# A change to a kernel

A Trainium2 kernel in Tile for eight cores. Each change is traced through the code before it is run; then its result is given, and at the end why.

## The inputs

From the reference program:

~~~python
kernel_name = 'mk_adaln_ffn_d1_seqx_r8_a5725b'
~~~

The reference program's inputs, by name, type and shape, before any split over the cores:

~~~text
x: bfloat16 [32, 128, 128]
cond_1024: bfloat16 [32, 128]
L0_cond_Wx: bfloat16 [128, 512]
L0_cond_Wh: bfloat16 [128, 512]
L0_cond_b: bfloat16 [512]
L0_ffn_norm_weight: bfloat16 [128]
L0_ffn_router_w: bfloat16 [8, 128]
L0_ffn_sw1: bfloat16 [128, 512]
L0_ffn_sb1: bfloat16 [512]
L0_ffn_sw2: bfloat16 [512, 128]
L0_ffn_sb2: bfloat16 [128]
L0_ffn_ew1: bfloat16 [8, 128, 512]
L0_ffn_eb1: bfloat16 [8, 512]
L0_ffn_ew2: bfloat16 [8, 512, 128]
L0_ffn_eb2: bfloat16 [8, 128]
~~~

## The kernel

This version passes the check below.

~~~python
import numpy as np
import concourse.bass as bass
from concourse import mybir
from concourse.masks import make_identity
from concourse.libnrt import PhysicalAddress, get_dma_mask_from_physical, logical_to_physical_core_id
ACT = mybir.ActivationFunctionType
ALU = mybir.AluOpType
F32, BF16, F16, I32 = mybir.dt.float32, mybir.dt.bfloat16, mybir.dt.float16, mybir.dt.int32
B, T = 4, 128
K = 8
HB = 4
TOL = 2.0 ** -9
E, H, D, C = 8, 512, 128, 4
BOTH_ACT = (1, 3, 6)
R2 = 32 + E + 1
WARM, SPIN, KEEP = 13, 44, 44
class Op:
    def __init__(self, prio, cost, emit, deps=(), take=(), give=(), after=0, order=()):
        (self.eng, self.cost), = cost.items()
        self.prio, self.emit, self.deps, self.order = prio, emit, list(deps), list(order)
        self.take, self.give, self.after = take, give, after
LAT = {"DVE": {"DVE": 127, "ACT": 128, "PE": 176, "Pool": 155}, "ACT": {"DVE": 152, "ACT": 140, "PE": 176, "Pool": 155},
       "PE": {"DVE": 196, "ACT": 197, "PE": 0, "Pool": 200}, "Pool": {"DVE": 150, "ACT": 150, "PE": 150, "Pool": 100}}
def arrange(ops, slots):
    free, slots, end, todo, t, out, back = {}, dict(slots), {}, sorted(ops, key=lambda o: o.prio), 0, [], []
    while todo:
        for rel in [r for r in back if r[0] <= t]:
            back.remove(rel)
            slots[rel[1]] += 1
        nxt, pick = [r[0] for r in back], None
        for op in todo:
            if any(d not in end for d in op.deps) or any(d not in end for d in op.order):
                continue
            at = max([op.after, free.get(op.eng, 0)] + [end[d] + LAT[d.eng][op.eng] for d in op.deps])
            if at > t:
                nxt.append(at)
            elif all(slots[p] >= 1 for p in op.take):
                pick = op
                break
        if pick is None:
            t = min(n for n in nxt if n > t)
            continue
        for p in pick.take:
            slots[p] -= 1
        end[pick] = free[pick.eng] = t + pick.cost
        for p in pick.give:
            back.append((end[pick] + 180, p))
        out.append(pick)
        todo.remove(pick)
    return out
def input_shard_spec():
    cores = ("core_a", "core_b", "hbm")
    return {"x": (cores, None, None), "cond_1024": (cores, None)}
def kernel(tc, ins, outs):
    nc = tc.nc
    x, out = ins["x"], outs[0]
    pe, act, dve, pool, sp = nc.tensor, nc.scalar, nc.vector, nc.gpsimd, nc.sync
    with tc.sbuf_pool(name="const", bufs=1) as cp, \
            tc.sbuf_pool(name="work", bufs=2) as wp, \
            tc.sbuf_pool(name="h1p", bufs=HB) as hp, \
            tc.psum_pool(name="pb", bufs=6) as pb, \
            tc.psum_pool(name="pm", bufs=2) as pm:
        act.preload_act_table_set("sigmoid_and_others")
        xr = cp.tile([128, 2, 2, D], BF16, name="xr")
        xf = x[:, :, :].flatten().rearrange("(a p f) -> p a f", a=2, p=128)
        sp.dma_start(out=xr[:].rearrange("p a j d -> p a (j d)"), in_=xf)
        wx = cp.tile([128, 512], BF16, name="wx")
        sp.dma_start(out=wx[:], in_=ins["L0_cond_Wx"][:, :])
        wh = cp.tile([128, 512], BF16, name="wh")
        sp.dma_start(out=wh[:], in_=ins["L0_cond_Wh"][:, :])
        brow = cp.tile([128, 128], BF16, name="brow")
        sel = cp.tile([128, 4, T], BF16, name="sel_t")
        zero = cp.tile([128, 128], BF16, name="zero")
        pool.memset(zero[:], 0.0)
        pool.memset(brow[:], 0.0)
        pool.memset(sel[:], 0.0)
        for r, slot in enumerate((0, 1, 3, 2)):
            pool.memset(sel[32 * r:32 * r + 1, slot, :], 2.0 if slot == 2 else 1.0)
        act.dma_start(out=brow[0:128:32, :], in_=ins["L0_cond_b"][:].rearrange("(g d) -> g d", g=4))
        cond = cp.tile([128, B], BF16, name="cond")
        act.dma_start(out=cond[:], in_=ins["cond_1024"][:, :].rearrange("b d -> d b"))
        ident = cp.tile([128, 128], BF16, name="identity")
        make_identity(nc, ident[:])
        w1 = cp.tile([128, E + 1, H], BF16, name="w1")
        sp.dma_start(out=w1[:, 0:E, :], in_=ins["L0_ffn_ew1"][:, :, :].rearrange("e d h -> d e h"))
        sp.dma_start(out=w1[:, E, :], in_=ins["L0_ffn_sw1"][:, :])
        w2 = cp.tile([128, E + 1, C, D], BF16, name="w2")
        sp.dma_start(out=w2[:, 0:E], in_=ins["L0_ffn_ew2"][:, :, :].rearrange("e (p c) o -> p e c o", c=C))
        sp.dma_start(out=w2[:, E], in_=ins["L0_ffn_sw2"][:, :].rearrange("(p c) o -> p c o", c=C))
        b1b = cp.tile([128, E + 1, C], BF16, name="b1b")
        sp.dma_start(out=b1b[:, 0:E], in_=ins["L0_ffn_eb1"][:, :].rearrange("e (p c) -> p e c", c=C))
        sp.dma_start(out=b1b[:, E], in_=ins["L0_ffn_sb1"][:].rearrange("(p c) -> p c", c=C))
        b2 = cp.tile([R2, D], BF16, name="b2")
        pool.memset(b2[:], 0.0)
        for at in (0, 32):
            sp.dma_start(out=b2[at:at + E, :], in_=ins["L0_ffn_eb2"][:, :])
            sp.dma_start(out=b2[at + E:at + E + 1, :], in_=ins["L0_ffn_sb2"][:].rearrange("(a o) -> a o", a=1))
        rw = cp.tile([E, D], BF16, name="rw")
        sp.dma_start(out=rw[:], in_=ins["L0_ffn_router_w"][:, :])
        nwb = cp.tile([128, 1], BF16, name="nwb")
        sp.dma_start(out=nwb[:], in_=ins["L0_ffn_norm_weight"][:].rearrange("(p a) -> p a", a=1))
        wxg = cp.tile([128, 128], BF16, name="wxg")
        whg = cp.tile([128, 128], BF16, name="whg")
        whn = cp.tile([128, 512], BF16, name="whn")
        wxs = [wx[:, 0:128], wx[:, 128:256], wxg[:], wx[:, 256:384]]
        whs = [wh[:, 0:128], wh[:, 128:256], whg[:], wh[:, 256:384]]
        whm = [whn[:, 0:128], whn[:, 128:256], whn[:, 384:512], whn[:, 256:384]]
        xT = cp.tile([128, B, T], BF16, name="xT")
        hs = [cp.tile([128, B, T + 1], F16, name=f"hs{u}") for u in range(2)]
        pool.memset(hs[0][:], 0.0)
        bank = [pb.tile([128, 4, T], F32, name="bank", tag="z") for b in range(B)]
        spare = pb.tile([128, 128], F32, name="spare", tag="z")
        def spin():
            pe.matmul(spare[:], zero[:], zero[:], start=True, stop=True, skip_group_check=True)
        def bias(b):
            pe.matmul(bank[b][:], brow[:], sel[:], start=True, stop=False, skip_group_check=True)
        with tc.manual_schedule(engines={mybir.EngineType.PE, mybir.EngineType.DVE}):
            for n in range(WARM):
                spin()
            for a in range(2):
                xps = pm.tile([128, 2, 128], BF16, name="xps", tag="m")
                for j in range(2):
                    pe.transpose(xps[:, j, :], xr[:, a, j, :], ident[:])
                dst = xT[:, 2 * a:2 * a + 2, :].rearrange("d b (q j) -> d j (b q)", j=2)
                if a == 0:
                    dve.tensor_copy(dst, xps[:])
                else:
                    act.copy(dst, xps[:])
            bias(0)
            dve.tensor_scalar(wxg[:], wx[:, 384:512], 2.0, None, ALU.mult)
            dve.tensor_copy(hs[0][:, :, 0], cond[:])
            dve.tensor_scalar(whg[:], wh[:, 384:512], 2.0, None, ALU.mult)
            for b in range(B):
                for g in (0, 1, 3, 2):
                    pe.matmul(bank[b][:, g, :], wxs[g], xT[:, b, :], start=False, stop=False, skip_group_check=True)
                for g, w in ((0, whs[0]), (1, whs[1]), (3, whs[3]), (2, wh[:, 384:512]), (2, wh[:, 384:512])):
                    pe.matmul(bank[b][:, g, 0:1], w, hs[0][:, b, 0:1], start=False, stop=True, skip_group_check=True)
                if b < B - 1:
                    bias(b + 1)
            dve.tensor_scalar(whn[:, 0:384], wh[:, 0:384], -1.0, None, ALU.mult)
            dve.tensor_scalar(whn[:, 384:512], wh[:, 384:512], -2.0, None, ALU.mult)
        pool.tensor_copy(hs[1][:, :, 0], hs[0][:, :, 0])
        def sweep_ops(k, b, prio, prev):
            old, new = hs[k % 2], hs[(k + 1) % 2]
            bk, dt, q = bank[b], F16, {}
            def gates():
                q["gt"] = wp.tile([128, 4, T], dt, name=f"gt{b}", tag=f"gt{b}{dt}")
                act.activation(q["gt"][:], bk[:], ACT.Sigmoid)
            def take_old():
                n = 1 if k == 0 else T
                for g in range(4):
                    pe.matmul(bk[:, g, 0:n], whm[g], old[:, b, 0:n], start=False, stop=True, skip_group_check=True)
            def inp():
                q["u"] = wp.tile([128, T], F32, name=f"u{b}")
                dve.scalar_tensor_tensor(q["u"][:], q["gt"][:, 2, :], 0.5, q["gt"][:, 0, :], ALU.subtract, ALU.mult)
            def cell():
                q["cc"] = wp.tile([128, T], F32, name=f"cc{b}")
                dve.tensor_tensor_scan(q["cc"][:], q["gt"][:, 1, :], q["u"][:], 0.0, ALU.mult, ALU.add)
            def tanh():
                q["th"] = wp.tile([128, T], dt, name=f"th{b}", tag=f"th{b}{dt}")
                act.activation(q["th"][:], q["cc"][:], ACT.Tanh, scale=2.0)
            def hid():
                dve.tensor_tensor(new[:, b, 1:T + 1], q["gt"][:, 3, :], q["th"][:], ALU.mult)
            def add_new():
                for g in range(4):
                    pe.matmul(bk[:, g, :], whs[g], new[:, b, 0:T], start=False, stop=True, skip_group_check=True)
            last = k + 1 == K
            o1 = Op(prio, {"ACT": 478}, gates, prev, give=("z",) if last else (), after=0 if k or b == 0 else 420 + 560 * b)
            o2 = Op(prio, {"DVE": 202}, inp, [o1])
            o3 = Op(prio, {"DVE": 316}, cell, [o2])
            o4 = Op(prio, {"ACT": 200}, tanh, [o3])
            o5 = Op(prio, {"DVE": 135}, hid, [o4])
            if last and b == 1:
                idle = [Op(99, {"PE": 66}, spin, [o5], give=("z",) if n + 1 == KEEP else ()) for n in range(KEEP)]
                for p, n in zip(idle, idle[1:]):
                    n.deps.append(p)
                return [o1, o2, o3, o4, o5] + idle, [o5]
            if last:
                return [o1, o2, o3, o4, o5], [o5]
            o6 = Op(prio, {"PE": 110 if k == 0 else 270}, take_old, [o1])
            o7 = Op(prio, {"PE": 270}, add_new, [o5, o6])
            return [o1, o2, o6, o3, o4, o5, o7], [o7]
        hfin, hlast = hs[K % 2], hs[(K - 1) % 2]
        rT = cp.tile([128, E], BF16, name="rT")
        b1 = cp.tile([128, E + 1, C], F32, name="b1")
        pool.tensor_copy(b1[:], b1b[:])
        nb1 = cp.tile([128, E + 1, C], F32, name="nb1")
        pool.tensor_scalar(nb1[:], b1b[:], -1.0, None, ALU.mult)
        b1z = cp.tile([128, E + 1, 2, 64], BF16, name="b1z")
        pool.memset(b1z[:], 0.0)
        for e in range(E + 1):
            if e not in BOTH_ACT:
                pool.tensor_copy(b1z[:, e, :, e:e + 33:32], b1b[:, e, 2:4].unsqueeze(2).broadcast_to([128, 2, 2]))
        b2s = cp.tile([R2, D], F32, name="b2s")
        b2w = cp.tile([128, D], BF16, name="b2w")
        pool.memset(b2w[:], 0.0)
        wides = [cp.tile([128, 2, 128], BF16, name=f"wide{a}") for a in range(2)]
        wide = []
        for a in range(2):
            pool.memset(wides[a][:], 0.0)
            wide.append(wides[a][:, :, 0:64].rearrange("p j (a b) -> p j a b", a=2))
            pool.memset(wide[a][:, :, :, E:E + 1], 1.0)
        def bias_ops(prio, after):
            q = {}
            def f_mm():
                q["c"] = pm.tile([R2, D], F32, name="corr", tag="m")
                todo = [(e, c) for e in range(E + 1) for c in range(2) if e not in BOTH_ACT]
                for e, c in todo:
                    pe.matmul(q["c"][:], b1z[:, e, c, 0:R2], w2[:, e, 2 + c, :], start=(e, c) == todo[0],
                              stop=(e, c) == todo[-1])
            def f_sum():
                dve.tensor_tensor(b2s[:], q["c"][:], b2[:], ALU.add)
            def f_hi():
                dve.tensor_copy(b2w[0:R2], b2s[:])
            def f_lo():
                dve.tensor_tensor(b2w[32:R2], b2s[32:R2], b2w[32:R2], ALU.subtract)
            def f_rps():
                q["r"] = pm.tile([128, E], BF16, name="rps", tag="m")
                pe.transpose(q["r"][:], rw[:], ident[0:E, 0:E])
            def f_rT():
                dve.tensor_copy(rT[:], q["r"][:])
            r = Op(prio, {"PE": 10}, f_rps, take=("m",), after=after)
            r2 = Op(prio, {"DVE": 70}, f_rT, [r], give=("m",))
            a = Op(prio, {"PE": 800}, f_mm, take=("m",), after=after)
            b = Op(prio, {"DVE": 200}, f_sum, [a], give=("m",))
            c = Op(prio, {"DVE": 130}, f_hi, [b])
            return [r, r2, a, b, c, Op(prio, {"DVE": 200}, f_lo, [c])]
        nws = cp.tile([128, 1], F32, name="nws")
        pool.tensor_scalar(nws[:], nwb[:], float(np.sqrt(128.0)), None, ALU.mult)
        ones = cp.tile([128, 128], BF16, name="ones")
        pool.memset(ones[:], 1.0)
        mhalf = cp.tile([128, 2], F32, name="mhalf")
        pool.memset(mhalf[:], -0.5)
        ones16 = cp.tile([128, 1], F16, name="ones16")
        pool.memset(ones16[:], 1.0)
        W = [2 * D + 2, 2 * D]
        flat = [cp.tile([128, W[a]], BF16, name=f"res{a}") for a in range(2)]
        res = [flat[a][:, 0:2 * D].rearrange("p (j d) -> p j d", j=2) for a in range(2)]
        every = [cp.tile([128, 8, W[a]], BF16, name=f"every{a}") for a in range(2)]
        pool.memset(flat[0][:, 2 * D:], 0.0)
        for a in range(2):
            pool.memset(every[a][:], 0.0)
        of = out[:, :, :].flatten().rearrange("(r a p f) -> a p r f", r=8, a=2, p=128)
        def share():
            with tc.collective(replica_groups=[list(range(8))], shared_outs=[every[0][:]], sems=1) as col:
                (recv,) = col.sems
                col.remote_dma_broadcast_einops(every[0][:], flat[0][:], remote_sem=recv, repeat="R p f -> S p R f")
                col.wait_inc(recv, 16, acquire=[every[0][:]])
        def gather():
            with tc.collective(replica_groups=[list(range(8))], shared_outs=[every[1][:]], sems=1) as col:
                (recv,) = col.sems
                for arm in tc.SwitchCoreId([mybir.EngineType.Pool]):
                    rank = arm.logical % 8
                    phys = [logical_to_physical_core_id(arm.logical - rank + r, arm.node_id_4) for r in range(8)]
                    masks = [get_dma_mask_from_physical(p, phys[0]) for p in phys]
                    root = PhysicalAddress.from_phys(phys[0], node_id=arm.node_id_4)
                    col.remote_dma(every[1][:, rank, :], flat[1][:], remote_sem=recv,
                                   pid=root.pnc, routing_id=root.rid, dma_engine_mask=masks[rank])
                    if rank == 0:
                        col.wait_inc(recv, sum(m.bit_count() for m in masks), acquire=[every[1][:]])
        def store(a, engines):
            n = 8 // len(engines)
            for u, eng in enumerate(engines):
                eng.dma_start(out=of[a, :, n * u:n * u + n], in_=every[a][:, n * u:n * u + n, 0:2 * D])
        def two(a):
            return a.rearrange("p (b t) -> p b t", b=2)
        hns, combs, combTs, accs = {}, {}, {}, {}
        order = [0, 1, 2, E, 3, 4, 5, 6, 7]
        def norm_ops(pr, prio, prev, t=""):
            t = t + str(pr)
            hsrc = hfin[:, 2 * pr:2 * pr + 2, 1:T + 1]
            q, ops = {}, []
            def step(eng, cost, emit, take=(), give=(), deps=None):
                ops.append(Op(prio, {eng: cost}, emit, (ops[-1:] or prev) if deps is None else deps, take, give))
                return ops[-1]
            def f_sq():
                q["sq"] = cp.tile([128, 256], BF16, name="sq" + t)
                dve.tensor_tensor(two(q["sq"][:]), hsrc, hsrc, ALU.mult)
            def f_sps():
                q["sps"] = pm.tile([128, 2], F32, name="sps", tag="m")
                for j in range(2):
                    pe.matmul(q["sps"][:, j:j + 1], q["sq"][:, j::2], ones[:, 0:1], start=True, stop=True)
            def f_ssum():
                q["ssum"] = cp.tile([128, 2], F32, name="ssum" + t)
                dve.tensor_scalar(q["ssum"][:], q["sps"][:], 128 * 1e-8, None, ALU.add)
            def f_pow():
                q["rtok"] = cp.tile([128, 2], F16, name="rtok" + t)
                pool.tensor_tensor(q["rtok"][:], q["ssum"][:], mhalf[:], ALU.pow)
            def f_rs():
                q["rs"] = pm.tile([128, 256], F32, name="rs", tag="m")
                for j in range(2):
                    pe.matmul(q["rs"][:, j::2], q["rtok"][:, j:j + 1].broadcast_to([128, 128]), ident[:],
                              start=True, stop=True)
            def f_hn():
                hns[pr] = cp.tile([128, 256], F16, name="hn" + t)
                dve.scalar_tensor_tensor(two(hns[pr][:]), hsrc, nws[:], two(q["rs"][:]), ALU.mult, ALU.mult)
            def f_lps():
                q["lps"] = pm.tile([128, 2, E], F32, name="lps", tag="m")
                for j in range(2):
                    pe.matmul(q["lps"][:, j, :], hns[pr][:, j::2], rT[:], start=True, stop=True)
            def f_prob():
                q["prob"] = cp.tile([128, 2, E], F32, name="prob" + t)
                act.activation(q["prob"][:], q["lps"][:], ACT.Sigmoid)
            def f_max():
                q["m8"] = cp.tile([128, 2, 8], F32, name="m8" + t)
                for j in range(2):
                    dve.max(q["m8"][:, j, :], q["prob"][:, j, :])
            def f_den():
                q["den"] = cp.tile([128, 2], F32, name="den" + t)
                dve.scalar_tensor_tensor(q["den"][:], q["m8"][:, :, 0], 1e-6, q["m8"][:, :, 1], ALU.add, ALU.add)
                dve.memset(q["m8"][:, :, 2:8], -1.0)
            def f_match():
                q["rden"] = cp.tile([128, 2], F32, name="rden" + t)
                dve.reciprocal(q["rden"][:], q["den"][:])
                q["rest"] = cp.tile([128, 2, E], F32, name="rest" + t)
                for j in range(2):
                    dve.match_replace(q["rest"][:, j, :], q["m8"][:, j, :], q["prob"][:, j, :], 0.0)
            def f_sub():
                combs[pr] = cp.tile([128, 2, E], F32, name="comb" + t)
                dve.tensor_tensor(combs[pr][:], q["prob"][:], q["rest"][:], ALU.subtract)
            def f_scale():
                dve.tensor_tensor(combs[pr][:], combs[pr][:], q["rden"][:].unsqueeze(2).broadcast_to([128, 2, E]),
                                  ALU.mult)
            def f_comb9():
                dve.tensor_copy(wide[pr][:, :, :, 0:E], combs[pr][:].unsqueeze(2).broadcast_to([128, 2, 2, E]))
            def f_cT():
                q["cT"] = pm.tile([128, 256], BF16, name="cT", tag="m")
                for j in range(2):
                    pe.transpose(q["cT"][:, 128 * j:128 * j + 128], wides[pr][:, j, :],
                                 ident[:])
            def f_combT():
                combTs[pr] = cp.tile([128, 256], BF16, name="combT" + t)
                dve.tensor_copy(combTs[pr][:], q["cT"][:])
            step("DVE", 202, f_sq)
            step("PE", 60, f_sps, take=("m",))
            step("DVE", 67, f_ssum, give=("m",))
            step("Pool", 664, f_pow)
            step("PE", 132, f_rs, take=("m",))
            hn = step("DVE", 396, f_hn, give=("m",))
            step("PE", 40, f_lps, take=("m",))
            step("ACT", 64, f_prob, give=("m",))
            step("DVE", 154, f_max)
            step("DVE", 130, f_den)
            step("DVE", 220, f_match)
            step("DVE", 80, f_sub)
            comb = step("DVE", 80, f_scale)
            step("DVE", 120, f_comb9)
            step("PE", 140, f_cT, take=("m",))
            cT = step("DVE", 200, f_combT, give=("m",))
            return ops, hn, comb, cT
        def ffn_ops(pr, prio, hn, comb, cT, t=""):
            ops, sums = [], []
            accs[pr] = cp.tile([128, 2, D], F32, name=f"acc{t}{pr}")
            for ei, e in enumerate(order):
                def unit(ei=ei, e=e, q={}):
                    q = {}
                    pri = prio + ei
                    def first(cc):
                        def f():
                            if cc == 0:
                                q["h1"] = hp.tile([128, C, 256], BF16, name="h1")
                            q[cc] = pb.tile([128, 2, 256], F32, name="z", tag="z")
                            for u in range(2):
                                c = 2 * cc + u
                                pe.matmul(q[cc][:, u, :], w1[:, e, c::C], hns[pr][:], start=True, stop=True)
                        return f
                    def relu(c):
                        def f():
                            act.activation(q["h1"][:, c, :], q[c // 2][:, c % 2, :], ACT.Relu, bias=b1[:, e, c:c + 1])
                        return f
                    def relu_left():
                        dve.tensor_tensor(q["h1"][:, 2:4, :], q[1][:],
                                          nb1[:, e, 2:4].unsqueeze(2).broadcast_to([128, 2, 256]), ALU.max)
                    def second(j):
                        def f():
                            if j == 0:
                                q["o"] = pb.tile([128, 2, D], F32, name="o", tag="z")
                            for c in range(C):
                                pe.matmul(q["o"][:, j, :], q["h1"][:, c, j::2], w2[:, e, c, :], start=(c == 0),
                                          stop=(c == C - 1 and e != E))
                            if e == E:
                                pe.matmul(q["o"][:, j, :], combTs[pr][:, 128 * j:128 * j + 128], b2w[:],
                                          start=False, stop=True)
                        return f
                    def add(j):
                        def f():
                            acc, o = accs[pr], q["o"]
                            if e == E:
                                dve.tensor_tensor(acc[:], o[:], acc[:], ALU.add)
                                return
                            dst = res[pr][:, j, :] if e == order[-1] else acc[:, j, :]
                            dve.scalar_tensor_tensor(dst, o[:, j, :], combs[pr][:, j, e:e + 1],
                                                     xr[:, pr, j, :] if ei == 0 else acc[:, j, :], ALU.mult, ALU.add)
                        return f
                    l0 = Op(pri + 0.5, {"PE": 262}, first(0), [hn], take=("h1", "z"))
                    l1 = Op(pri + 0.5, {"PE": 262}, first(1), [hn], order=[l0], take=("z",))
                    r0 = Op(pri, {"ACT": 358}, relu(0), [l0])
                    r1 = Op(pri, {"ACT": 358}, relu(1), [l0], order=[r0], give=("z",))
                    if e in BOTH_ACT:
                        r2 = Op(pri, {"ACT": 358}, relu(2), [l1])
                        r3 = Op(pri, {"ACT": 358}, relu(3), [l1], order=[r2], give=("z",))
                        rs = [r0, r1, r2, r3]
                    else:
                        rs = [r0, r1, Op(pri, {"DVE": 602}, relu_left, [l1], give=("z",))]
                    m0 = Op(pri, {"PE": 265 if e != E else 331}, second(0), rs + ([cT] if e == E else []), take=("z",))
                    m1 = Op(pri, {"PE": 265 if e != E else 331}, second(1), order=[m0], give=("h1",))
                    if e == E:
                        a = [Op(pri, {"DVE": 335}, add(0), [m1] + sums[-1:], give=("z",))]
                    else:
                        a = [Op(pri, {"DVE": 263}, add(0), [m1, comb] + sums[-1:])]
                        a.append(Op(pri, {"DVE": 263}, add(1), [m1, comb] + sums[-1:], order=[a[0]], give=("z",)))
                    sums.append(a[-1])
                    ops.extend([l0, l1] + rs + [m0, m1] + a)
                unit()
            return ops
        diff = cp.tile([128, B * T], F32, name="diff")
        good = cp.tile([128, B * T], BF16, name="good")
        sure = cp.tile([128, 1], F16, name="sure")
        flag = cp.tile([1, 1], I32, name="flag")
        def check_ops(prio, prev, results):
            ops, q = [], {}
            for b in range(B):
                cols = slice(b * T, b * T + T)
                def f_diff(b=b, cols=cols):
                    pool.tensor_tensor(diff[:, cols], hfin[:, b, 1:T + 1], hlast[:, b, 1:T + 1], ALU.subtract)
                def f_mul(cols=cols):
                    pool.tensor_tensor(diff[:, cols], diff[:, cols], diff[:, cols], ALU.mult)
                def f_good(cols=cols):
                    pool.tensor_scalar(good[:, cols], diff[:, cols], TOL * TOL, None, ALU.is_le)
                ops.append(Op(prio, {"Pool": 300}, f_diff, prev[b]))
                ops.append(Op(prio, {"Pool": 330}, f_mul, ops[-1:]))
                ops.append(Op(prio, {"Pool": 400}, f_good, ops[-1:]))
            def f_cols():
                q["c"] = pm.tile([128, 1], F32, name="cnt", tag="m")
                for b in range(B):
                    pe.matmul(q["c"][:], good[:, b * T:b * T + T], ones[:, 0:1], start=(b == 0), stop=(b == B - 1))
            def f_mark():
                dve.tensor_scalar(flat[0][:, 2 * D:2 * D + 1], q["c"][:], B * T - 0.5, None, ALU.is_gt)
            def f_share():
                share()
                store(0, (sp,))
            def f_sure():
                dve.tensor_reduce(sure[:], every[0][:, :, 2 * D], axis=mybir.AxisListType.X, op=ALU.min)
            def f_total():
                q["n"] = pm.tile([1, 1], F32, name="total", tag="m")
                pe.matmul(q["n"][:], sure[:], ones16[:], start=True, stop=True)
            def f_flag():
                dve.tensor_scalar(flag[:], q["n"][:], 127.5, None, ALU.is_lt)
            ops.append(Op(prio, {"PE": 120}, f_cols, ops[2::3], take=("m",)))
            ops.append(Op(prio, {"DVE": 70}, f_mark, ops[-1:], give=("m",)))
            ops.append(Op(prio, {"Pool": 3600}, f_share, ops[-1:] + results))
            ops.append(Op(prio, {"DVE": 70}, f_sure, ops[-1:]))
            ops.append(Op(prio, {"PE": 30}, f_total, ops[-1:], take=("m",)))
            ops.append(Op(prio, {"DVE": 70}, f_flag, ops[-1:], give=("m",)))
            return ops
        steps, ends = [], []
        for b in range(B):
            prev = []
            for k in range(K):
                ops, prev = sweep_ops(k, b, k + 1.1 * (b // 2), prev)
                steps += ops
            ends.append(prev)
        for pr in range(2):
            norm, hn, comb, cT = norm_ops(pr, 0, ends[2 * pr] + ends[2 * pr + 1])
            ffn = ffn_ops(pr, 20 + 20 * pr, hn, comb, cT)
            steps += norm + ffn
            if pr == 0:
                done = ffn[-1:]
        check = check_ops(15, [e + norm[3:4] for e in ends], done)
        steps += check + bias_ops(15, 9000)
        steps += [Op(99, {"PE": 107}, spin, after=150 * n) for n in range(SPIN)]
        Eng = mybir.EngineType
        with tc.manual_schedule(engines={Eng.PE, Eng.Activation, Eng.DVE, Eng.Pool}):
            for op in arrange(steps, {"z": 1, "m": 2, "h1": HB}):
                op.emit()
        _, (bad,) = nc.values_load_multi_w_load_instructions(flag[0:1, 0:1], min_val=0, max_val=1)
        with tc.If(bad > 0):
            hst = cp.tile([128, B], F16, name="hst")
            cst = cp.tile([128, B], F32, name="cst")
            dve.tensor_copy(hst[:], hfin[:, :, 0])
            dve.memset(cst[:], 0.0)
            with tc.For_i(0, T, 1) as t:
                bk = pm.tile([128, 4, B], F32, name="bk", tag="m")
                pe.matmul(bk[:], brow[:], sel[:, :, 0:B], start=True, stop=False, skip_group_check=True)
                for g in range(4):
                    pe.matmul(bk[:, g, :], wxs[g], xT[:, :, bass.ds(t, 1)], start=False, stop=False,
                              skip_group_check=True)
                    pe.matmul(bk[:, g, :], whs[g], hst[:], start=False, stop=True, skip_group_check=True)
                sg = wp.tile([128, 4, B], F32, name="sgf")
                act.activation(sg[:], bk[:], ACT.Sigmoid)
                gg = wp.tile([128, B], F32, name="ggf")
                dve.tensor_scalar(gg[:], sg[:, 2, :], 2.0, -1.0, ALU.mult, ALU.add)
                dve.tensor_tensor(gg[:], gg[:], sg[:, 0, :], ALU.mult)
                dve.tensor_tensor(cst[:], cst[:], sg[:, 1, :], ALU.mult)
                dve.tensor_tensor(cst[:], cst[:], gg[:], ALU.add)
                act.activation(gg[:], cst[:], ACT.Tanh)
                dve.tensor_tensor(hst[:], gg[:], sg[:, 3, :], ALU.mult)
                pool.tensor_copy(hfin[:, :, bass.ds(t + 1, 1)].rearrange("p b a -> p (b a)"), hst[:])
            for pr in range(2):
                ops, hn, comb, cT = norm_ops(pr, 0, [], "f")
                for op in ops + ffn_ops(pr, 0, hn, comb, cT, "f"):
                    op.emit()
            share()
            store(0, (sp,))
        gather()
        store(1, (sp, act))
~~~

## The check

Each version is built for the chip and then run in the instruction-level simulator with its race detector on. The run must end, and the outputs must be finite and agree with the reference within bounds. A version can fail by a data race, a semaphore race, a deadlock, NaN or inf, wrong values, a read of memory that it has not written, or a refusal by the build. The simulator fills memory that was never written with NaN and refuses most reads of bytes that still belong to an earlier tile. Tile gives a tile its slot at its first write; tiles of one tag take their slots in the order in which the code first writes them, while other ready work may be reordered; a deadlock over slots is found when the kernel is built.

## Change 1, to the kernel above

~~~diff
--- before.py
+++ after.py
@@ -337,7 +337,7 @@
             step("Pool", 664, f_pow)
             step("PE", 132, f_rs, take=("m",))
             hn = step("DVE", 396, f_hn, give=("m",))
-            step("PE", 40, f_lps, take=("m",))
+            step("PE", 40, f_lps, take=("m",), deps=[hn, consts[1]])
             step("ACT", 64, f_prob, give=("m",))
             step("DVE", 154, f_max)
             step("DVE", 130, f_den)
@@ -402,7 +402,7 @@
                         rs = [r0, r1, r2, r3]
                     else:
                         rs = [r0, r1, Op(pri, {"DVE": 602}, relu_left, [l1], give=("z",))]
-                    m0 = Op(pri, {"PE": 265 if e != E else 331}, second(0), rs + ([cT] if e == E else []), take=("z",))
+                    m0 = Op(pri, {"PE": 265 if e != E else 331}, second(0), rs + ([cT, consts[-1]] if e == E else []), take=("z",))
                     m1 = Op(pri, {"PE": 265 if e != E else 331}, second(1), order=[m0], give=("h1",))
                     if e == E:
                         a = [Op(pri, {"DVE": 335}, add(0), [m1] + sums[-1:], give=("z",))]
@@ -453,6 +453,7 @@
             ops.append(Op(prio, {"PE": 30}, f_total, ops[-1:], take=("m",)))
             ops.append(Op(prio, {"DVE": 70}, f_flag, ops[-1:], give=("m",)))
             return ops
+        consts = bias_ops(15, 9000)
         steps, ends = [], []
         for b in range(B):
             prev = []
@@ -467,7 +468,7 @@
             if pr == 0:
                 done = ffn[-1:]
         check = check_ops(15, [e + norm[3:4] for e in ends], done)
-        steps += check + bias_ops(15, 9000)
+        steps += check + consts
         steps += [Op(99, {"PE": 107}, spin, after=150 * n) for n in range(SPIN)]
         Eng = mybir.EngineType
         with tc.manual_schedule(engines={Eng.PE, Eng.Activation, Eng.DVE, Eng.Pool}):
~~~

### Trace

1. Hunks in order.
   - `f_lps` step in `norm_ops`: dependency list becomes `[hn, consts[1]]` instead of the default `ops[-1:]`. Tag `m`, reads `hns`, `rT`.
   - `m0` in `ffn_ops`: for `e == E` the list gains `consts[-1]`. Tag `z`, reads `b2w`, `combTs`.
   - New line `consts = bias_ops(15, 9000)` before the `steps` loops.
   - `steps += check + consts` replaces the call made there. No tile, shape, semaphore or emitted instruction is added.

2. Which Ops do the indices name? `bias_ops` returns `[r, r2, a, b, c, Op(... f_lo, [c])]`, six entries. `consts[1]` is `r2`, whose `f_rT` does `dve.tensor_copy(rT[:], q["r"][:])`. `consts[-1]` is `f_lo`, the last writer of `b2w[32:R2]`; it depends on `c` (`f_hi`, writing `b2w[0:R2]`), which depends on `b`, then `a`. So each consumer now names the producer of what it reads: `f_lps` takes `rT[:]` as moving operand, and the `e == E` branch takes `b2w[:]`. The indices match.

3. Is `consts` bound before use? `norm_ops` and `ffn_ops` read it as a closure variable of `kernel`. Their first calls are in the `for pr in range(2)` loop, after the new line. The fallback calls under `tc.If(bad > 0)` come later still. `bias_ops` merely builds Ops; `pm.tile` is called inside `f_mm` and `f_rps` at emit time, so moving the call up allocates nothing earlier. It is called once, so no Op is emitted twice.

4. Does overriding `deps` lose an edge? `step` uses `(ops[-1:] or prev) if deps is None else deps`. For `f_lps`, `ops[-1]` was the Op just returned as `hn`, and `hn` remains in the list. It is assigned on the line above. For `m0`, `rs` and `cT` are kept. No edge disappears.

5. Can `arrange` get stuck? Initial slots are `z` 1, `m` 2, `h1` 4. The new waits hang on `r`, `r2`, `a`, `b`, `c`, `f_lo`. `r` and `a` have no deps, are released at 9000, and take one `m` each; `r2` and `b` give it back 180 later. Neither takes `z` or `h1`. For a cycle through the new waits, an `m` holder would have to wait on `f_lps` or on E's `m0`. The holders:
   - `f_sps` is released by `f_ssum`, `f_rs` by `f_hn`, `f_lps` by `f_prob`, `f_cT` by `f_combT`, each the immediate successor.
   - `f_cols` and `f_total` are released by `f_mark` and `f_flag`, also immediate.
   
   None waits on the two changed Ops while holding. E's unit holds one `h1` while waiting for `f_lo`, which needs only DVE and `m`. The latency lookup is `LAT["DVE"]["PE"]` = 176, present. The new waits therefore end, and the loop likely drains.

6. Does the emission order change? Run by hand: before 9000 there are sweeps only. ACT alone needs about 478 + 200 = 678 per sweep per `b`, times 32, roughly 21,700, so the norms of pair 0 (ready after its eight sweeps) lie beyond 9000 by a margin: one chain is near 478+202+316+200+135+270 plus latencies, above 2,300 per sweep, about 18,000 for eight. `r` and `r2` cost 10 and 70. If they are placed before `f_lps` the new edge is already met and the sequence is the old one. If DVE contention (prio 15 against sweep prio up to 8.1) delays `f_lo`, E's `m0` simply follows it; the old list could have allowed the reverse, which would read `b2w[32:R2]` before `f_lo` writes the corrections. The edge can only move consumers after producers.

7. Could a delayed E `m0` upset the `z` order in Tile? E is `order[3]`; `z` tiles are made in emit order, and `arrange` counts slots before each take. A later `m0` keeps its own `take`/`give`, and `m1` follows through `order=[m0]`. `add` Ops chain through `sums`, so accumulation stays in list order. `f_lo` does not need `z`.

8. Fallback path: `for op in ops + ffn_ops(...)` calls `op.emit()` in list order and ignores `deps`. The new entries are inert; `rT` and `b2w` were written in the scheduled part beforehand.

9. PSUM accumulation flags: `f_mm`, `second` and `f_lps` keep `start`/`stop` as they were. The Trainium skill says accumulation depends on the first matmul of a group clearing the bank's bits; no group is re-flagged or merged here, and `rps`, `corr`, `lps` are separate `m` tiles.

10. Weighing: no instruction, operand or tile is new; the riskiest change is E's `m0` waiting on `f_lo` while holding `h1`, closed by `f_lo`'s chain needing only `m` and DVE. The forecast is a pass with the same or a stricter order.

Verdict before the run: it passes the check (chance of passing: 96 in 100).

### Result

The version passed the check.

## Why change 1 passed

A near version read memory that it had not written, or went out of bounds:

~~~text
concourse.bass_interp.WorkerFailure: Worker process crashed during simulation: 1 (exit code 1), 2 (exit code 1), 3 (exit code 1), 4 (exit code 1), 5 (exit code 1), 6 (exit code 1), 7 (exit code 1), 8 (exit code 1)
Worker 1 raised RuntimeError: Attempt to read data for sbuf tensor rT_235 (id: 26) accessed memory that's uninitialized
(The other workers' errors are in this exception's `raised`, and on stderr.)
~~~

From that version to this one:

~~~diff
--- before.py
+++ after.py
@@ -20,29 +20,33 @@
         self.prio, self.emit, self.deps, self.order = prio, emit, list(deps), list(order)
         self.take, self.give, self.after = take, give, after
-ORDER = (
-    0, 1, 2, 3, 54, 4, 55, 56, 152, 5, 57, 6, 206, 153, 154, 58, 155, 7, 207, 59, 209, 156, 60, 8, 210, 208, 157, 9,
-    61, 10, 158, 211, 11, 62, 212, 159, 12, 63, 64, 213, 13, 160, 161, 65, 162, 14, 66, 214, 67, 163, 15, 215, 164,
-    68, 17, 165, 216, 18, 16, 69, 166, 494, 515, 19, 514, 71, 505, 217, 20, 167, 72, 70, 218, 21, 169, 501, 219, 73,
-    507, 170, 525, 22, 74, 220, 171, 168, 24, 75, 172, 221, 522, 222, 25, 76, 173, 521, 23, 26, 78, 27, 223, 79, 77,
-    174, 28, 511, 175, 80, 176, 224, 81, 29, 177, 512, 225, 82, 31, 226, 178, 520, 32, 30, 83, 227, 33, 179, 85, 34,
-    228, 86, 499, 506, 35, 484, 230, 519, 84, 87, 231, 487, 36, 88, 180, 232, 229, 38, 89, 523, 516, 181, 503, 233,
-    39, 37, 90, 234, 40, 92, 41, 183, 93, 91, 235, 42, 236, 94, 237, 184, 95, 43, 238, 182, 185, 96, 45, 509, 186,
-    239, 504, 46, 498, 97, 240, 187, 47, 44, 99, 241, 48, 188, 98, 100, 493, 242, 49, 510, 101, 190, 102, 50, 486,
-    244, 189, 103, 502, 51, 478, 191, 104, 52, 192, 245, 105, 193, 53, 106, 243, 246, 194, 247, 107, 492, 260, 108,
-    508, 248, 479, 109, 261, 195, 110, 111, 112, 262, 485, 197, 113, 517, 263, 196, 249, 198, 495, 250, 199, 114,
-    251, 264, 115, 200, 265, 252, 116, 117, 118, 201, 119, 480, 476, 253, 266, 276, 477, 267, 277, 202, 278, 254,
-    268, 280, 285, 279, 120, 286, 255, 269, 295, 203, 296, 289, 270, 121, 122, 256, 290, 123, 124, 281, 271, 299,
-    287, 125, 282, 288, 304, 272, 257, 126, 297, 305, 283, 127, 291, 298, 273, 284, 292, 258, 308, 274, 306, 312,
-    300, 204, 293, 307, 301, 275, 340, 314, 205, 259, 309, 294, 315, 310, 359, 342, 302, 313, 303, 343, 360, 322,
-    361, 316, 311, 323, 362, 128, 317, 331, 326, 332, 324, 318, 467, 325, 335, 319, 461, 333, 363, 464, 341, 320,
-    334, 350, 458, 321, 351, 344, 465, 364, 327, 459, 345, 328, 354, 462, 352, 336, 468, 365, 375, 353, 329, 376,
-    466, 330, 366, 377, 337, 367, 469, 379, 346, 378, 384, 463, 347, 338, 460, 386, 355, 368, 339, 385, 387, 369,
-    356, 348, 388, 470, 370, 380, 349, 389, 394, 371, 357, 381, 396, 471, 395, 358, 403, 382, 397, 472, 390, 383,
-    405, 391, 398, 411, 406, 412, 392, 413, 404, 372, 393, 399, 414, 407, 373, 415, 400, 430, 416, 374, 431, 401,
-    432, 421, 402, 422, 434, 423, 408, 433, 409, 425, 424, 417, 418, 410, 439, 481, 426, 419, 441, 427, 473, 420,
-    440, 442, 449, 428, 443, 450, 429, 435, 444, 453, 436, 451, 474, 445, 452, 437, 129, 446, 438, 130, 131, 132,
-    454, 447, 455, 448, 133, 134, 135, 136, 456, 500, 496, 457, 482, 137, 138, 139, 475, 140, 141, 142, 143, 497,
-    144, 145, 490, 146, 491, 147, 148, 489, 524, 149, 488, 150, 483, 513, 151, 518,
-)
+LAT = {"DVE": {"DVE": 127, "ACT": 128, "PE": 176, "Pool": 155}, "ACT": {"DVE": 152, "ACT": 140, "PE": 176, "Pool": 155},
+       "PE": {"DVE": 196, "ACT": 197, "PE": 0, "Pool": 200}, "Pool": {"DVE": 150, "ACT": 150, "PE": 150, "Pool": 100}}
+def arrange(ops, slots):
+    free, slots, end, todo, t, out, back = {}, dict(slots), {}, sorted(ops, key=lambda o: o.prio), 0, [], []
+    while todo:
+        for rel in [r for r in back if r[0] <= t]:
+            back.remove(rel)
+            slots[rel[1]] += 1
+        nxt, pick = [r[0] for r in back], None
+        for op in todo:
+            if any(d not in end for d in op.deps) or any(d not in end for d in op.order):
+                continue
+            at = max([op.after, free.get(op.eng, 0)] + [end[d] + LAT[d.eng][op.eng] for d in op.deps])
+            if at > t:
+                nxt.append(at)
+            elif all(slots[p] >= 1 for p in op.take):
+                pick = op
+                break
+        if pick is None:
+            t = min(n for n in nxt if n > t)
+            continue
+        for p in pick.take:
+            slots[p] -= 1
+        end[pick] = free[pick.eng] = t + pick.cost
+        for p in pick.give:
+            back.append((end[pick] + 180, p))
+        out.append(pick)
+        todo.remove(pick)
+    return out
 def input_shard_spec():
     cores = ("core_a", "core_b", "hbm")
@@ -334,5 +338,5 @@
             step("PE", 132, f_rs, take=("m",))
             hn = step("DVE", 396, f_hn, give=("m",))
-            step("PE", 40, f_lps, take=("m",))
+            step("PE", 40, f_lps, take=("m",), deps=[hn, consts[1]])
             step("ACT", 64, f_prob, give=("m",))
             step("DVE", 154, f_max)
@@ -399,5 +403,5 @@
                     else:
                         rs = [r0, r1, Op(pri, {"DVE": 602}, relu_left, [l1], give=("z",))]
-                    m0 = Op(pri, {"PE": 265 if e != E else 331}, second(0), rs + ([cT] if e == E else []), take=("z",))
+                    m0 = Op(pri, {"PE": 265 if e != E else 331}, second(0), rs + ([cT, consts[-1]] if e == E else []), take=("z",))
                     m1 = Op(pri, {"PE": 265 if e != E else 331}, second(1), order=[m0], give=("h1",))
                     if e == E:
@@ -450,4 +454,5 @@
             ops.append(Op(prio, {"DVE": 70}, f_flag, ops[-1:], give=("m",)))
             return ops
+        consts = bias_ops(15, 9000)
         steps, ends = [], []
         for b in range(B):
@@ -464,10 +469,10 @@
                 done = ffn[-1:]
         check = check_ops(15, [e + norm[3:4] for e in ends], done)
-        steps += check + bias_ops(15, 9000)
+        steps += check + consts
         steps += [Op(99, {"PE": 107}, spin, after=150 * n) for n in range(SPIN)]
         Eng = mybir.EngineType
         with tc.manual_schedule(engines={Eng.PE, Eng.Activation, Eng.DVE, Eng.Pool}):
-            for n in ORDER:
-                steps[n].emit()
+            for op in arrange(steps, {"z": 1, "m": 2, "h1": HB}):
+                op.emit()
         _, (bad,) = nc.values_load_multi_w_load_instructions(flag[0:1, 0:1], min_val=0, max_val=1)
         with tc.If(bad > 0):
~~~

The easiest place to break is `rT`: `f_lps` reads it as the moving operand, and only `f_rT` writes it. In `norm_ops` the default `ops[-1:]` names only `hn`, so nothing in the Op graph puts `f_rT` before `f_lps`. `deps=[hn, consts[1]]` does: `consts[1]` is `r2`, and `arrange` skips an Op while `any(d not in end for d in op.deps)`, so `f_rT` is emitted first. `[cT, consts[-1]]` does the same for `b2w`, since `f_lo` follows `f_hi`.

Emission order matters because Tile derives dependencies from accesses in traced order; a read traced before its write has no producer.

The near version emitted `steps[n]` by a fixed `ORDER` and listed neither edge. Its run stopped with "sbuf tensor rT_235 ... accessed memory that's uninitialized". Its table, whose numbers index `steps`, places the `f_lps` read of pair 0, number 266, ahead of the `f_rT` write, number 477 (`253, 266, 276, 477`); the message does not name the instruction, but `f_lps` is the only reader of `rT`. The diff changes both the emission and the edges. The kernel before change 1 has the new emission without the edges and passed, so the fixed table made the fault: in that kernel `arrange` with `after=9000` and priority placed the constants early enough by its timing estimate, and the edges now make that order certain.

On a chip. No chip run of this version is shown, and a pass in the simulator leaves that open.

The trace in hindsight. The forecast was right. Steps 2 and 4 decided it: the indices name the producers and `hn` is kept. Step 5's "None waits on the two changed Ops while holding" is true of the `m` holders it lists; E's `m0` does wait while its unit holds the `h1` that `l0` took, as the next sentence there says. Steps 5 and 10 leave out that the chain to `f_lo` also needs PE, for `f_mm`; that `f_lo` is reached still stands, since no Op holds an engine while it waits and the chain takes no slot but `m`. Step 6's "before 9000 there are sweeps only" is false: the `SPIN` Ops with `after=150 * n` fall there too, but they have priority 99 and take no slot. Step 6's chain sum, 478+202+316+200+135+270, is 1,601 before latencies; with 152+127+128+152+176+197 it is 2,533, so "above 2,300" holds, and eight give about 20,000. Step 8's "written in the scheduled part beforehand" holds. The pass settles the doubt about slots in step 7.

To carry over. When a kernel's emission order comes from a list scheduler, check that each Op's `deps` and `order` lead, directly or through other Ops, to the writer of every tile it reads that an Op writes, constants included, rather than relying on start times or a fixed order; and check that the indices used pick those writers.
